# A change to a kernel

A Trainium2 kernel in raw Bass. Each change is traced through the code before it is run; then its result is given, and at the end why.

## The inputs

From the reference program:

~~~python
kernel_name = 'mk_flamingo_gated_d2_seqx_r8_3d5a85'
~~~

The reference program's inputs, by name, type and shape:

~~~text
x: float32 [4, 512, 128]
ctx_1024: float32 [4, 77, 128]
g_xattn: float32 [2]
g_ffn: float32 [2]
L0_xattn_ln_l_w: float32 [128]
L0_xattn_ln_l_b: float32 [128]
L0_xattn_ln_c_w: float32 [128]
L0_xattn_ln_c_b: float32 [128]
L0_xattn_Wq: float32 [128, 1024]
L0_xattn_Wkv: float32 [128, 2048]
L0_xattn_Wo: float32 [1024, 128]
L0_xattn_bo: float32 [128]
L0_ffn_gate_w: float32 [16, 128]
L0_ffn_gate_b: float32 [16]
L0_ffn_We1: float32 [16, 128, 64]
L0_ffn_be1: float32 [16, 64]
L0_ffn_We2: float32 [16, 64, 128]
L0_ffn_be2: float32 [16, 128]
L0_ffn_We3: float32 [16, 128, 64]
L0_ffn_be3: float32 [16, 64]
L0_ffn_ws1: float32 [128, 128]
L0_ffn_bs1: float32 [128]
L0_ffn_ws2: float32 [128, 128]
L0_ffn_bs2: float32 [128]
L0_ffn_ws3: float32 [128, 128]
L0_ffn_bs3: float32 [128]
L1_ffn_Wg: float32 [128, 8]
L1_ffn_alpha: float32 [8]
L1_ffn_ln_w: float32 [8, 128]
L1_ffn_ln_b: float32 [8, 128]
L1_ffn_fc1_w: float32 [8, 128, 512]
L1_ffn_fc1_b: float32 [8, 512]
L1_ffn_fc2_w: float32 [8, 512, 128]
L1_ffn_fc2_b: float32 [8, 128]
~~~

## The kernel

This version passes the check below. Parts that the changes do not touch are left out, as marked.

~~~python
from contextlib import ExitStack
import concourse.bass as bass
from concourse import mybir
ALU = mybir.AluOpType
ACT = mybir.ActivationFunctionType
AX = mybir.AxisListType
F32 = mybir.dt.float32
U32 = mybir.dt.uint32
F32R = mybir.dt.float32r
P = 128
B, N, D = 4, 512, 128
S = 77
W = 16
C = N // W
H, DH = 16, 64
# ... lines 16 to 19 left out
BIG = 1e30
KC = [128] * (HS // 128) + [HS % 128]
SCORE_HEADS = [6, 5, 5]
STEPS = S + C - 1
# ... lines 24 to 30 stand in the diff
I_COLS, I_CT, I_CLT, I_WQ, I_K, I_V, I_A, I_BT, I_B = 0, 1, 2, 3, 5, 13, 21, 37, 53
N_PREP = I_B + 3 * B
BY_ACT = [n < I_A or n % 2 == 0 for n in range(N_PREP)]
def emptied(n):
    acts = sum(BY_ACT[:n + 1])
# ... lines 36 to 38 left out
def build(nc, a, out, stage=9):
    ctx = ExitStack()
    with ctx:
        at = {}
        def sb(name, shape, dt=F32):
            at[name] = (nc.sbuf_base + 31) // 32 * 32
            return ctx.enter_context(nc.sbuf_tensor(name, shape, dt))
        def part(name, region, words, shape):
            return nc.alloc_sbuf_tensor_at(name, shape, F32R, offset=at[region] + 4 * words)
        def sem(name):
            return ctx.enter_context(nc.semaphore(name))
        X = sb("X", [P, W, D])
        Y = sb("Y", [P, W, D])
        Y2 = sb("Y2", [P, W, D])
        T1 = sb("T1", [P, W, P])
        T2 = sb("T2", [P, W, P])
        stats = sb("stats", [P, W, 6])
        lnw = sb("lnw", [P, 13, W])
        eps_col = sb("eps_col", [P, 1])
        unused = sb("unused", [P, 1])
        ident = sb("ident", [P, P])
# ... lines 60 to 64 left out
        tg = sb("tg", [P, 4])
# ... lines 66 to 69 left out
        cn = sb("cn", [S, B, D])
# ... lines 71 to 84 left out
        A = sb("A", [P, B, HS])
        R3 = sb("R3", [P, B * HS])
        BT = R3[:, :].rearrange("p (b n) -> p b n", b=B)
# ... lines 88 to 90 left out
        R4 = sb("R4", [P, len(KC) * N])
        PT = R4[:, :].rearrange("p (k n) -> p k n", k=len(KC))
# ... lines 93 to 178 left out
        base = r3(W, S)
        Bcv = Bc[:, :, :, :].rearrange("p b k d -> p (b k d)")
        Dsk = Bcv[:, 0:STEPS * ROWW].rearrange("p (t w) -> p t w", w=ROWW)
        Rh = Bcv[:, 1900:1900 + (STEPS + 1) * (W + 2)].rearrange("p (t w) -> p t w", w=W + 2)
        MH0 = R3o[0]
        mh = r3(STEPS, ROWW)
        du = R4[:, 0:STEPS * W].rearrange("p (t w) -> p t w", w=W)
        V = R4[:, STEPS * W:2 * STEPS * W].rearrange("p (t w) -> p t w", w=W)
        Vn_flat = base.rearrange("p w i -> p (w i)")
        Vn = Vn_flat.rearrange("p (i w) -> p i w", w=W)
        first = sb("first", [P, 1])
        block_last = sb("block_last", [P, 1])
        jj1 = sb("jj1", [P, W])
        jj2 = sb("jj2", [P, W])
        jrow = sb("jrow", [S, N])
# ... lines 194 to 202 stand in the diff
            return PS[0:parts, k, lo:lo + n]
        Dscr = nc.dram_tensor("Dscr", [P, PADROWS * ROWW], F32, kind="Internal").ap()
        Vscr = nc.dram_tensor("Vscr", [P, STEPS * W], F32, kind="Internal").ap()
        Dskew = bass.AP(Dscr.tensor, (C - 1) * ROWW,
                        [[C * PADROWS * ROWW, B], [(PADROWS - 1) * ROWW, C], [1, STEPS * ROWW]])
        Vskew = bass.AP(Vscr.tensor, 0, [[C * STEPS * W, B], [(STEPS + 1) * W, C], [1, S * W]])
        in_x, in_ctx, in_rows, in_wkv, in_wq, in_wo, in_small, in_e0, in_fc1, in_fc2 = map(sem, [
            "in_x", "in_ctx", "in_rows", "in_wkv", "in_wq", "in_wo", "in_small", "in_e0", "in_fc1", "in_fc2"])
        const0, consts, sel_ready, dve_consts = map(sem, ["const0", "consts", "sel_ready", "dve_consts"])
        ln_math, ln_var, ln_sqrt, ln_shift, ln_dve, ln_act = map(sem, [
            "ln_math", "ln_var", "ln_sqrt", "ln_shift", "ln_dve", "ln_act"])
        t_done, t_evac = map(sem, ["t_done", "t_evac"])
        prep_done, prep_act, prep_dve, misc_act, misc_dve = map(sem, [
            "prep_done", "prep_act", "prep_dve", "misc_act", "misc_dve"])
        lat_slot, b_slot, score_done, exp_done, softmax_step, pt_done, pt_free, pv_done, pv_free = map(sem, [
# ... lines 218 to 224 stand in the diff
        w0_hi, w0_lo, x0_lo_done = map(sem, ["w0_hi", "w0_lo", "x0_lo_done"])
# ... lines 226 to 239 stand in the diff
        N_ROWS_DMA = len(COL)
        N_SMALL = 6
        N_CONSTS = 1 + 4 * B + 3
# ... lines 243 to 253 stand in the diff
                   for w, w_hi, w_lo in ((we1, we1_hi, we1_lo), (we3, we3_hi, we3_lo), (we2, we2_hi, we2_lo))]
        def prep_out(n, copy):
            k = 2 + n % 4
            if n == I_COLS:
                copy(cols[:, 0:NROWS], bank(k, NROWS))
                return copy(cols[:, NROWS:NROWS + E0], bank(k, E0, lo=NROWS))
# ... lines 260 to 267 left out
            if n < I_B:
                dst, h = (A, n - I_A) if n < I_BT else (BT, n - I_BT)
                return copy(dst[:, :, S * h:S * h + S], bank(k, B * S).rearrange("p (b s) -> p b s", b=B))
            b, g = (n - I_B) // 3, (n - I_B) % 3
            src = PS[:, k, :].rearrange("p (k d) -> p k d", k=4)
            if g < 2:
# ... lines 274 to 279 stand in the diff
            for name, src, n in (("ln_l_w", "L0_xattn_ln_l_w", 0), ("ln_l_b", "L0_xattn_ln_l_b", 0),
                                 ("ln_c_w", "L0_xattn_ln_c_w", 0), ("ln_c_b", "L0_xattn_ln_c_b", 0),
                                 ("bo", "L0_xattn_bo", 0), ("bs1", "L0_ffn_bs1", 0), ("bs2", "L0_ffn_bs2", 0),
# ... lines 283 to 285 left out
                v = a[src]
# ... lines 287 to 292 left out
                sp.dma_start(rows[COL[name]:COL[name] + max(n, 1), :], v).then_inc(in_rows, 16)
            sp.dma_start(gate_rows[:, :], a["L0_ffn_gate_w"]).then_inc(in_small, 16)
            sp.dma_start(wq, a["L0_xattn_Wq"]).then_inc(in_wq, 16)
            sp.dma_start(we1[:, :, :], a["L0_ffn_We1"].rearrange("e d i -> d e i")).then_inc(in_e0, 16)
            sp.dma_start(we3[:, :, :], a["L0_ffn_We3"].rearrange("e d i -> d e i")).then_inc(in_e0, 16)
            sp.dma_start(we2[:, :, :], a["L0_ffn_We2"].rearrange("(q e) i d -> (e i) q d", e=2)).then_inc(in_e0, 16)
            for k in (0, LO):
                sp.dma_start(be2[k:k + E0, :], a["L0_ffn_be2"]).then_inc(in_e0, 16)
            sp.dma_start(ws1[:, :], a["L0_ffn_ws1"]).then_inc(in_e0, 16)
            sp.dma_start(ws2[:, :], a["L0_ffn_ws2"]).then_inc(in_e0, 16)
            sp.dma_start(ws3[:, :], a["L0_ffn_ws3"]).then_inc(in_e0, 16)
            sp.wait_ge(prep_done, N_PREP)
            sp.dma_start(fc1, a["L1_ffn_fc1_w"].rearrange("e d f -> d e f")).then_inc(in_fc1, 16)
            sp.dma_start(fc2, a["L1_ffn_fc2_w"].rearrange("e (f i) d -> i e f d", i=P)).then_inc(in_fc2, 16)
            sp.wait_ge(dtw_init, 1)
            sp.dma_start(Dscr[:, 0:(C - 1) * ROWW], bigrow).then_inc(d_stored, 16)
            sp.dma_start(Dscr[:, (C - 1 + S) * ROWW:PADROWS * ROWW], bigrow).then_inc(d_stored, 16)
            sp.wait_ge(cost_sqrt, 1)
            sp.dma_start(Dscr[:, (C - 1) * ROWW:(C - 1 + S) * ROWW],
                         Dt.rearrange("p t w -> p (t w)")).then_inc(d_stored, 16)
# ... lines 313 to 319 stand in the diff
            for g in range(4):
                sp.wait_ge(t_evac, 4 * T_OUT + g + 1)
                sp.dma_start(ov[:, 4 * g:4 * g + 4, :], X[:, 4 * g:4 * g + 4, :]).then_inc(stored, 16)
            sp.wait_ge(stored, 64)
        @block.gpsimd
        def _(g):
            g.memset(ident[:, :], 0.0).then_inc(const0, 1)
# ... lines 327 to 329 left out
            g.affine_select(out=ident[:, :], in_=ident[:, :], compare_op=ALU.not_equal, fill=1.0, base=0,
                            pattern=[[-1, P]], channel_multiplier=1).then_inc(consts, 1)
# ... lines 332 to 341 left out
            for b in range(B):
                q = slice(C * b, C * b + C)
                g.wait_ge(consts, 1 + 4 * b)
                g.affine_select(out=first[q, :], in_=first[q, :], compare_op=ALU.not_equal, fill=0.0, base=0,
                                pattern=[[0, 1]], channel_multiplier=1).then_inc(consts, 1)
                g.wait_ge(consts, 2 + 4 * b)
                g.affine_select(out=block_last[q, :], in_=block_last[q, :], compare_op=ALU.not_equal, fill=BIG,
                                base=-(C - 1), pattern=[[0, 1]], channel_multiplier=1).then_inc(consts, 1)
                g.wait_ge(consts, 3 + 4 * b)
                g.iota(jj1[q, :], pattern=[[2, W]], base=1, channel_multiplier=2 * W,
                       allow_small_or_imprecise_dtypes=True).then_inc(consts, 1)
                g.wait_ge(consts, 4 + 4 * b)
# ... lines 354 to 360 stand in the diff
            g.affine_select(out=low[:, :, :], in_=low[:, :, :], compare_op=ALU.is_gt, fill=0.0, base=0,
                            pattern=[[1, 4], [-1, 4]], channel_multiplier=0).then_inc(consts, 1)
            for k in range(2):
# ... lines 364 to 366 left out
                g.affine_select(out=v, in_=v, compare_op=ALU.not_equal, fill=1.0, base=-LO * k,
                                pattern=[[-2, E0 // 2], [-1, 2], [0, F0]], channel_multiplier=1).then_inc(sel_ready, 1)
                g.affine_select(out=sel1_words[:, :, :], in_=sel1_words[:, :, :], compare_op=ALU.not_equal, fill=1.0,
                                base=-LO * k, pattern=[[-1, E1], [0, P]], channel_multiplier=1).then_inc(sel_ready, 1)
# ... lines 371 to 375 left out
            def lat_copy(n, b, j):
                g.tensor_copy(latb[:, j, :].rearrange("p (w c) -> p w c", c=C),
                              T1[:, 4 * j:4 * j + 4, bass.ds(b * C, C)]).then_inc(lat_slot, 1)
            for j in range(4):
                g.wait_ge(t_evac, 4 * T_LAT + j + 1)
# ... lines 381 to 391 left out
            for n, (w, w_hi, w_lo) in enumerate(SPLIT0):
                g.wait_ge(w0_hi, n + 1)
                g.tensor_tensor(w_lo, w, w_hi.bitcast(F32), ALU.subtract).then_inc(w0_lo, 1)
            for k in range(4):
                r = slice(4 * k, 4 * k + 4)
                g.wait_ge(t_evac, 4 * T_E0 + k + 1)
                g.tensor_tensor(x0_lo[:, r, :], T1[:, r, :], x0_hi[:, r, :].bitcast(F32), ALU.subtract).then_inc(x0_lo_done, 1)
            g.wait_ge(be2_split, 2)
            g.wait_ge(sel_ready, 9)
            g.tensor_tensor(be2_lo[0:E0, :], be2[0:E0, :], be2_hi[0:E0, :].bitcast(F32), ALU.subtract).then_inc(be2_split, 1)
            g.wait_ge(b1_done, 1)
# ... lines 403 to 421 stand in the diff
            for e in range(E1):
                g.wait_ge(fc_hi, E1 + e + 1)
                g.tensor_tensor(fc2_lo[:, e, :, :], fc2[:, e, :, :], fc2_hi[:, e, :, :].bitcast(F32),
                                ALU.subtract).then_inc(fc_lo, 1)
            for k in range(4):
                r = slice(4 * k, 4 * k + 4)
                g.wait_ge(t_evac, 4 * T_E1 + k + 1)
                g.tensor_tensor(x1_lo[:, r, :], T2[:, r, :], x1_hi[:, r, :].bitcast(F32), ALU.subtract).then_inc(x1_lo_done, 1)
        @block.vector
        def _(v):
            v.memset(vals[:, S:S + 1], 2.0 * N).then_inc(dve_consts, 1)
# ... lines 433 to 439 left out
            def ln_step(ins):
                ins.then_inc(ln_math, 1)
# ... lines 442 to 444 left out
            def ln_statistics(k, src, n, ready, forms, parts=P):
                for w in range(n):
                    ready(w)
                    ins = v.bn_stats(stats[0:parts, w, :], src[:, w, :])
                ln_step(ins)
                ln_so_far()
                q = lnw[0:parts, :, 0:n]
                st = stats[0:parts, 0:n, :]
                v.tensor_tensor(q[:, 1, :], st[:, :, 1], st[:, :, 4], ALU.subtract)
                v.tensor_tensor(q[:, 0, :], st[:, :, 1], st[:, :, 4], ALU.add)
                ln_step(v.tensor_tensor(q[:, 2, :], st[:, :, 2], st[:, :, 5], ALU.add))
                ln_so_far()
                ln_step(v.scalar_tensor_tensor(out=q[:, 4, :], in0=q[:, 1, :], scalar=0.25, in1=q[:, 1, :],
                                               op0=ALU.mult, op1=ALU.mult))
                v.tensor_scalar(q[:, 3, :], q[:, 0, :], 0.5, None, ALU.mult)
                ln_so_far()
                ln_step(v.scalar_tensor_tensor(out=q[:, 5, :], in0=q[:, 2, :], scalar=1.0 / D, in1=q[:, 4, :],
                                               op0=ALU.mult, op1=ALU.add))
                ln_so_far()
                f = len(forms)
                for i, (scale, shift) in enumerate(forms):
                    ins = v.tensor_scalar(q[:, 6 + i, :], q[:, 5, :], scale, shift, ALU.mult, ALU.add)
                ins.then_inc(ln_var, 1)
                var, root, rstd = q[:, 6:6 + f, :], q[:, 8:8 + f, :], q[:, 10:10 + f, :]
                v.wait_ge(ln_sqrt, k + 1)
                ln_step(v.reciprocal(rstd, root))
                ln_so_far()
                ln_step(v.scalar_tensor_tensor(out=root, in0=rstd, scalar=-0.5, in1=var, op0=ALU.mult, op1=ALU.mult))
                ln_so_far()
                ln_step(v.tensor_tensor(root, root, rstd, ALU.mult))
                ln_so_far()
# ... lines 476 to 490 stand in the diff
                    x4 = X[:, 4 * g:4 * g + 4, :]
                    v.tensor_tensor(x4, bank(g % 2).rearrange("p (w d) -> p w d", w=4), x4, ALU.add).then_inc(t_evac, 1)
            v.wait_ge(in_ctx, 16)
            ln_statistics(LN_CTX, cn[:, :, :], B, lambda w: None, ONE_NORM, S)
# ... lines 495 to 501 stand in the diff
                v.tensor_scalar(T1[:, 4 * g:4 * g + 4, :], bank(g % 2).rearrange("p (w n) -> p w n", w=4),
                                col("ln_l_w"), col("ln_l_b"), ALU.mult, ALU.add).then_inc(t_evac, 1)
            for n in range(I_A, N_PREP):
# ... lines 505 to 508 left out
            v.tensor_tensor(bs2g[:, :], col("bs2"), tg[:, 2:3], ALU.mult).then_inc(misc_dve, 1)
            def softmax(n, j):
# ... lines 511 to 515 left out
                v.tensor_reduce(sums[:, 0, :], eh, AX.X, ALU.add).then_inc(softmax_step, 1)
# ... lines 517 to 519 left out
                v.tensor_tensor(eh, eh, sums[:, 1, :].unsqueeze(2).to_broadcast([P, H, S]), ALU.mult
                                ).then_inc(softmax_step, 1)
            def attention(b, last):
# ... lines 523 to 528 left out
                v.tensor_scalar(T2[:, :, bass.ds(b * C, C)], bank(6).rearrange("p (w c) -> p w c", w=W),
                                col("bo"), tg[:, 0:1], ALU.add, ALU.mult).then_inc(pv_free, 1)
            softmax(0, 0)
            softmax(1, 1)
            with v.Fori(0, B - 1) as b:
                attention(b, False)
# ... lines 535 to 541 stand in the diff
                r[0] += 1
            def so_far():
                v.wait_ge(route, r[0])
            def per_token(x, n):
                return x.unsqueeze(2).to_broadcast([P, W, n])
            def top_two(values, n):
                for w in range(W):
                    ins = v.max(top[:, w, :], values[:, w, :])
                did(ins)
                so_far()
                for w in range(W):
                    ins = v.max_index(topi[:, w, :], top[:, w, :], values[:, w, :])
                did(ins)
# ... lines 555 to 557 left out
                ie = iota_e[:, 0:n].unsqueeze(1).to_broadcast([P, W, n])
# ... lines 559 to 619 left out
            def glu_unit(b, u):
# ... lines 621 to 623 left out
                v.scalar_tensor_tensor(out=glu[:, u % 3, :], in0=bank(3 + u % 3),
                                       scalar=col("be3", u - 1) if u else col("bs3"), in1=silu[:, u % 3, :],
                                       op0=ALU.add, op1=ALU.mult).then_inc(glu0, 1)
            def block0(b, last):
                for u in range(9):
                    if u:
                        v.wait_ge(cb0, 8 * b + u)
                        v.wait_ge(glu0, 9 * b + u + 4)
                        v.tensor_tensor(glu[:, u % 3, :], glu[:, u % 3, :], bank(7), ALU.mult).then_inc(scaled0, 1)
# ... lines 633 to 635 left out
                    v.tensor_tensor(glu_lo[:, u % 3, :], glu[:, u % 3, :], glu_hi[:, u % 3, :].bitcast(F32),
                                    ALU.subtract).then_inc(glu_lo_done, 1)
# ... lines 638 to 640 left out
            block0(B - 1, True)
            add_back(T_X2)
            v.memset(mh[:, :, W:ROWW], BIG)
            v.memset(Rh[:, 0, :], BIG)
# ... lines 645 to 651 stand in the diff
            v.tensor_reduce(bb, Y2[:, :, :], AX.X, ALU.add).then_inc(cost_step, 1)
            v.wait_ge(cost_step, 2)
            v.tensor_tensor(base, aab.unsqueeze(1).to_broadcast([P, W, S]), bb.unsqueeze(2).to_broadcast([P, W, S]),
                            ALU.add).then_inc(cost_step, 1)
            v.wait_ge(cost_step, 3)
            v.tensor_copy(Dt[:, :, W:ROWW], block_last[:, :].unsqueeze(1).to_broadcast([P, S, 1]))
            for k, (lo, hi) in enumerate(COST_BANKS):
                v.wait_ge(cost_mm, k + 1)
                v.scalar_tensor_tensor(out=Dt[:, :, lo:hi].rearrange("p i w -> p w i"),
                                       in0=bank(2 + k, (hi - lo) * S).rearrange("p (w i) -> p w i", i=S), scalar=-2.0,
                                       in1=base[:, lo:hi, :], op0=ALU.mult, op1=ALU.add).then_inc(cost_step, 1)
# ... lines 663 to 667 left out
            shift = [C - 1] + list(range(C - 1))
            for t in range(STEPS):
                if t:
                    v.wait_ge(row_done, t)
                    v.stream_shuffle(Rh[:, t + 1, 0:1], Rh[:, t, W + 1:W + 2], shift)
                v.tensor_tensor(mh[:, t, 0:W], Rh[:, t, 1:1 + W], Rh[:, t, 0:W], ALU.min).then_inc(pre_done, 1)
# ... lines 674 to 679 stand in the diff
            v.wait_ge(v_loaded, 16)
            for n, i in enumerate(range(S - 1, -1, -1)):
                v.scalar_tensor_tensor(out=pick[:, :], in0=jj2[:, :], scalar=vals[:, i + 1:i + 2], in1=Vn[:, i, :],
                                       op0=ALU.is_le, op1=ALU.mult).then_inc(back, 1)
                v.wait_ge(back, 3 * n + 1)
                v.tensor_reduce(pickm[:, :], pick[:, :], AX.X, ALU.max).then_inc(back, 1)
                v.wait_ge(back, 3 * n + 2)
                v.tensor_reduce(vals[:, i:i + 1], pickm[:, :].to_broadcast([P, C]), AX.X, ALU.max,
# ... lines 688 to 704 stand in the diff
            so_far()
            top_two(lg1, E1)
            did(v.tensor_tensor(small[:, 0, :], top[:, :, 1], top[:, :, 0], ALU.subtract))
            v.wait_ge(route_exp, 2)
            did(v.tensor_scalar(small[:, 2, :], small[:, 1, :], 1.0, None, ALU.add))
# ... lines 710 to 712 left out
            did(v.tensor_tensor(small[:, 4, :], small[:, 1, :], small[:, 3, :], ALU.mult))
            so_far()
            v.tensor_tensor(oh1[:, :, 0:E1], oh1[:, :, 0:E1], per_token(small[:, 3, :], E1), ALU.mult)
            did(v.tensor_tensor(oh2[:, :, 0:E1], oh2[:, :, 0:E1], per_token(small[:, 4, :], E1), ALU.mult))
            so_far()
            did(v.tensor_tensor(oh1[:, :, 0:E1], oh1[:, :, 0:E1], oh2[:, :, 0:E1], ALU.add))
            so_far()
            did(v.tensor_tensor(comb[:, :, 0:E1], oh1[:, :, 0:E1],
                                alpha[:, :].unsqueeze(1).to_broadcast([P, W, E1]), ALU.mult))
# ... lines 722 to 728 left out
            def block1(b, last):
                acc = T1[:, bass.ds(4 * b, 4), :].rearrange("p w n -> p (w n)")
                for u in range(3, 35):
                    if not (last and u > 31):
                        gelu_low(b, u)
                    e, step = (u - 4) // 4, u % 4
# ... lines 735 to 754 left out
            for g in range(4):
                v.wait_ge(t_done, 4 * T_OUT + g + 1)
                x4 = X[:, 4 * g:4 * g + 4, :]
                v.scalar_tensor_tensor(out=x4, in0=bank(g % 2).rearrange("p (w d) -> p w d", w=4), scalar=tg[:, 3:4],
                                       in1=x4, op0=ALU.mult, op1=ALU.add).then_inc(t_evac, 1)
        @block.scalar
        def _(s):
            s.dma_start(X[:, :, :], xv).then_inc(in_x, 16)
# ... lines 763 to 773 left out
                return cols[:, COL[name] + k:COL[name] + k + 1]
            s.wait_ge(const0, 3)
            def bring(function):
                s.activation(unused[:, :], eps_col[:, :], function)
# ... lines 778 to 789 stand in the diff
                if BY_ACT[n]:
                    s.wait_ge(prep_done, n + 1)
                    if n == I_CLT:
                        s.wait_ge(prep_act, 1)
                        s.activation(clT, bank(2 + n % 4, B * S), ACT.Identity, bias=col("ln_c_b"),
                                     scale=col("ln_c_w")).then_inc(prep_act, 1)
                    else:
# ... lines 797 to 803 stand in the diff
            s.activation(tg[:, :], gains[:, :], ACT.Tanh).then_inc(misc_act, 1)
            bring(ACT.Exp)
            def exps(n, jj):
                s.wait_ge(pt_done, 3 * n + 3)
                h0 = 0
                for k, nh in enumerate(SCORE_HEADS):
                    s.wait_ge(score_done, 3 * n + k + 1)
                    s.activation(Et[:, jj % 4, h0 * S:(h0 + nh) * S], bank(2 + (3 * jj + k) % 4, nh * S), ACT.Exp,
                                 scale=DH ** -0.5).then_inc(exp_done, 1)
                    h0 += nh
            def weights_out(n, b, j):
                for g in range(3):
# ... lines 816 to 819 left out
                    src = PS[:, (3 * j + g) % 2, :].rearrange("p (k n) -> p k n", k=4)
                    if g < 2:
                        s.activation(PT[:, k0:k0 + 4, P * j:P * j + P], src, ACT.Copy).then_inc(pt_free, 1)
                    else:
                        s.activation(PT[:, 8, P * j:P * j + P], src[:, 0, :], ACT.Copy)
                        s.activation(PT[0:KC[9], 9, P * j:P * j + P], src[0:KC[9], 1, :], ACT.Copy).then_inc(pt_free, 1)
# ... lines 826 to 835 left out
            def t_copy(k, dst):
                for g in range(4):
                    s.wait_ge(t_done, 4 * k + g + 1)
                    s.activation(dst[:, 4 * g:4 * g + 4, :], bank(g % 2).rearrange("p (w n) -> p w n", w=4),
                                 ACT.Copy).then_inc(t_evac, 1)
            s.wait_ge(in_e0, 16 * 8)
            for w, w_hi, _ in SPLIT0:
                s.activation(w_hi, w, ACT.Copy).then_inc(w0_hi, 1)
            s.wait_ge(sel_ready, 9)
            for k in (0, LO):
# ... lines 846 to 852 stand in the diff
                    s.wait_ge(t_done, 4 * k + g + 1)
                    src = bank(g % 2).rearrange("p (w n) -> p w n", w=4)
                    s.activation(full[:, 4 * g:4 * g + 4, :], src, ACT.Copy)
                    s.activation(high[:, 4 * g:4 * g + 4, :], src, ACT.Copy).then_inc(t_evac, 1)
            def comb_high(layer, n):
                for g, k in enumerate(COMB_BANKS):
                    s.wait_ge(combT_done, 4 * layer + g + 1)
                    s.activation(combT[0:n, N * g:N * g + N], bank(k, parts=n), ACT.Copy).then_inc(comb_hi, 1)
            s.wait_ge(b_slot, B)
            t_copy_split(T_E0, T1, x0_hi)
            s.wait_ge(route, 2)
            s.activation(pr, scr, ACT.Exp).then_inc(route_exp, 1)
            bring(ACT.Silu)
            comb_high(0, E0)
            def silu_unit(b, u):
                s.wait_ge(up0, 9 * b + u + 1)
                u = u % 9
                s.activation(silu[:, u % 3, :], bank(u % 3), ACT.Silu,
                             bias=col("be1", u - 1) if u else col("bs1")).then_inc(silu0, 1)
# ... lines 872 to 879 left out
            def block0(b, last):
# ... lines 881 to 887 left out
                s.activation(T2[:, bass.ds(4 * b, 4), :], bank(6).rearrange("p (w n) -> p w n", w=4), ACT.Identity,
                             bias=bs2g[:, :], scale=tg[:, 2:3]).then_inc(acc0, 1)
# ... lines 890 to 894 left out
            glu_high(0, 0)
            with s.Fori(0, B - 1) as b:
                block0(b, False)
# ... lines 898 to 904 stand in the diff
            s.wait_ge(cost_step, 7)
            s.activation(Dt[:, :, 0:W], Dt[:, :, 0:W], ACT.Sqrt).then_inc(cost_sqrt, 1)
            for e in range(E1):
# ... lines 908 to 925 stand in the diff
            bring(ACT.Gelu_apprx_tanh)
            comb_high(1, E1)
            def gelu_unit(b, u):
# ... lines 929 to 931 left out
                s.activation(gelu[:, u % 4, :], bank(u % 4), ACT.Gelu_apprx_tanh, bias=b1c[:, u:u + 1]).then_inc(gelu1, 1)
# ... lines 933 to 943 left out
        def _(pe):
# ... lines 945 to 948 left out
            def t_set(k, src, ready, after=None):
                for g in range(4):
                    n = 4 * k + g
                    if n > 1:
                        pe.wait_ge(t_evac, n - 1)
                    for w in range(4 * g, 4 * g + 4):
                        ready(w)
                        ins = pe.transpose(bank(g % 2, P, lo=P * (w % 4)), src[:, w, :], ident[:, :])
                    ins.then_inc(t_done, 1)
                    if after and g:
# ... lines 959 to 964 stand in the diff
                def group(g):
                    pe.wait_ge(t_evac, 4 * k + g + 1)
                    for w in range(4 * g, 4 * g + 4):
                        ins = pe.matmul(bank(7, n, lo=n * w), T1[:, w, :], weights, start=True, stop=True)
                    if g == 3:
                        ins.then_inc(logits_done, 1)
                return group
            def transpose_comb(n):
                for g, k in enumerate(COMB_BANKS):
                    for q in range(4):
                        ins = pe.transpose(bank(k, P, n, P * q), comb[:, 4 * g + q, 0:n], ident[:, :])
                    ins.then_inc(combT_done, 1)
# ... lines 977 to 992 left out
            for b in range(B):
                ins = pe.transpose(bank(3, S, lo=S * b), cn[:, b, :], ident[0:S, 0:S])
            ins.then_inc(prep_done, 1)
            pe.wait_ge(ln_dve, B)
            for b in range(B):
                ins = pe.transpose(bank(4, S, lo=S * b), cln[:, b, :], ident[0:S, 0:S])
            ins.then_inc(prep_done, 1)
            pe.wait_ge(in_wq, 16)
            for g in range(2):
                k = item(I_WQ + g)
                for q in range(4):
                    ins = pe.transpose(bank(k, P, lo=P * q), wq[:, P * (4 * g + q):P * (4 * g + q + 1)], ident[:, :])
# ... lines 1005 to 1025 left out
            for b in range(B):
                for g, ks in enumerate(B_GROUPS):
                    k = item(I_B + 3 * b + g)
                    for q in ks:
                        ins = pe.transpose(bank(k, P, KC[q], P * (q % 4)), BT[:, b, P * q:P * q + KC[q]], ident[:, :])
# ... lines 1031 to 1044 left out
            def transpose_weights(n, j):
                pe.wait_ge(softmax_step, 4 * n + 4)
                for g, ks in enumerate(B_GROUPS):
                    pe.wait_ge(pt_free, 3 * n + g + 1)
                    for q in ks:
                        ins = pe.transpose(bank((3 * j + g) % 2, P, KC[q], P * (q % 4)),
                                           Et[:, j, P * q:P * q + KC[q]], ident[:, :])
                    ins.then_inc(pt_done, 1)
            def attention(b, last):
# ... lines 1054 to 1060 left out
                for q, kc in enumerate(KC):
                    ins = pe.matmul(bank(6), Bs[0:kc, q, :], PT[0:kc, q, :], start=(q == 0), stop=(q == len(KC) - 1))
# ... lines 1063 to 1120 left out
            for b in range(B):
                ins = pe.matmul(PS[C * b:C * b + C, 5, 0:S], ones[:, :], csq[:, b, :], start=True, stop=True)
            ins.then_inc(aab_done, 1)
            t_set(T_DTW, Y, normed(LN_DTW))
            pe.wait_ge(t_evac, 4 * T_DTW + 4)
            for k, (lo, hi) in enumerate(COST_BANKS):
                for w in range(lo, hi):
                    for b in range(B):
                        ins = pe.matmul(PS[C * b:C * b + C, 2 + k, S * (w - lo):S * (w - lo) + S],
                                        T1[:, w, C * b:C * b + C], cT[:, b, :], start=True, stop=True)
                ins.then_inc(cost_mm, 1)
            pe.wait_ge(in_fc1, 16)
            for e in range(E1):
                for f in range(4):
                    ins = pe.matmul(bank(7, 1, lo=4 * e + f), fc1[:, e, P * f:P * f + P],
                                    cols[:, COL["ln_b"] + e:COL["ln_b"] + e + 1], start=True, stop=True)
            ins.then_inc(b1_done, 1)
            pe.wait_ge(back, 3 * S)
            pe.wait_ge(dve_consts, 1)
            pe.transpose(bank(2, P, S), vals[:, 0:S], ident[:, :])
# ... lines 1141 to 1151 stand in the diff
                n = 32 * b + u
                if u > 31:
                    b, u = b + 1, u - 32
                e, f = u // 4, slice(P * (u % 4), P * (u % 4) + P)
# ... lines 1156 to 1159 left out
            def block1(b, last):
                for u in range(32):
# ... lines 1162 to 1165 left out
                    if f == 0:
                        pe.matmul(bank(6 + e % 2), sel1[:, e, :], combT[:, bass.ds(b * N, N)],
# ... lines 1168 to 1202 left out
~~~

## The check

Each version is built for the chip and then run in the instruction-level simulator with its race detector on. The run must end, and the outputs must be finite and agree with the reference within bounds. A version can fail by a data race, a semaphore race, a deadlock, NaN or inf, wrong values, a read of memory that it has not written, or a refusal by the build. The simulator fills memory that was never written with NaN and refuses most reads of bytes that still belong to an earlier tile.

## Change 1, to the kernel above

~~~diff
--- before.py
+++ after.py
@@ -24,7 +24,7 @@
 ROWW = W + 1
 PADROWS = S + 2 * (C - 1)
 E_HI, E_LO = 59874.14171519782, 1.670170079024566e-05
-CHOICE = [(0, 27), (27, 54), (54, 81), (81, STEPS)]
+CHOICE = [(0, 32), (32, 64), (64, 92), (92, STEPS)]
 R_COMB0, R_EXP1, R_L1 = 22, 6, 12
 LO = 32
 NROWS = 80
@@ -194,9 +194,10 @@
         vals = sb("vals", [P, S + 1])
         pick = sb("pick", [P, W])
         pickm = sb("pickm", [P, 1])
-        vcol = sb("vcol", [S, 2, P])
+        vcol = sb("vcol", [S, 2, B])
         Mb = R3[0:S, MH0:MH0 + 4 * N].rearrange("p (b n) -> p b n", b=B)
-        mge = R4[0:S, 0:4 * N].rearrange("p (b n) -> p b n", b=B)
+        away = R4[0:S, 0:4 * N].rearrange("p (b n) -> p b n", b=B)
+        span = sb("span", [S, 2, B])
         bigrow = Bcv[:, 4096:4096 + (C - 1) * ROWW]
         PS = ctx.enter_context(nc.psum_tensor("PS", [P, 8, 512], F32))
         def bank(k, n=512, parts=P, lo=0):
@@ -218,7 +219,7 @@
             "lat_slot", "b_slot", "score_done", "exp_done", "softmax_step", "pt_done", "pt_free", "pv_done", "pv_free"])
         logits_done, route, route_exp, combT_done, comb_hi, comb_lo = map(sem, [
             "logits_done", "route", "route_exp", "combT_done", "comb_hi", "comb_lo"])
-        be2_split = sem("be2_split")
+        be2_split, choice_dve, last_choice = map(sem, ["be2_split", "choice_dve", "last_choice"])
         b1_done, b1_out, fc1_scaled = map(sem, ["b1_done", "b1_out", "fc1_scaled"])
         up0, silu0, glu0, cb0, scaled0, glu_hi_done, glu_lo_done, down0, acc0 = map(sem, [
             "up0", "silu0", "glu0", "cb0", "scaled0", "glu_hi_done", "glu_lo_done", "down0", "acc0"])
@@ -226,14 +227,15 @@
         fc_hi, fc_lo, x1_lo_done = map(sem, ["fc_hi", "fc_lo", "x1_lo_done"])
         aab_done, cost_mm, cost_step, cost_sqrt, sq_done = map(sem, [
             "aab_done", "cost_mm", "cost_step", "cost_sqrt", "sq_done"])
-        choice_pool, al_evac, vcol_out = map(sem, ["choice_pool", "al_evac", "vcol_out"])
+        choice_pool, al_used, vcol_out, away_done = map(sem, [
+            "choice_pool", "al_used", "vcol_out", "away_done"])
         d_stored, d_loaded, v_stored, v_loaded = map(sem, ["d_stored", "d_loaded", "v_stored", "v_loaded"])
         dtw_init, row_done, pre_done, choice = map(sem, ["dtw_init", "row_done", "pre_done", "choice"])
         back, vcol_done, mask_done, al_done = map(sem, ["back", "vcol_done", "mask_done", "al_done"])
         up1, gelu1, cb1, cbs1, gelu_hi_done, gelu_lo_done, down1, y1_used, acc1 = map(sem, [
             "up1", "gelu1", "cb1", "cbs1", "gelu_hi_done", "gelu_lo_done", "down1", "y1_used", "acc1"])
         stored = sem("stored")
-        T_LAT, T_X1, T_E0, T_X2, T_DTW, T_X3, T_G1, T_E1, T_OUT = range(9)
+        T_LAT, T_X1, T_E0, T_X2, T_DTW, T_G1, T_E1, T_OUT = range(8)
         block = ctx.enter_context(nc.Block())
         xv = a["x"].rearrange("b (c w) d -> (b c) w d", w=W)
         ov = out.rearrange("b (c w) d -> (b c) w d", w=W)
@@ -243,11 +245,13 @@
         COST_BANKS = [(0, 6), (6, 12), (12, 16)]
         B_GROUPS = [range(0, 4), range(4, 8), range(8, 10)]
         COMB_BANKS = [2, 5, 6, 7]
-        LN_CTX, LN_LAT, LN_E0, LN_DTW, LN_G1, LN_E1 = range(6)
+        LN_CTX, LN_LAT, LN_E0, LN_DTW, LN_G1 = range(5)
+        LN_BY_ACT = [w for w in range(W) if w % 3 == 1]
+        LN_BY_DVE = [w for w in range(W) if w % 3 != 1]
         def ln_wait(eng, k, w=W - 1):
-            eng.wait_ge(ln_dve, B + W // 2 * (k - 1) + w // 2 + 1)
+            eng.wait_ge(ln_dve, B + len(LN_BY_DVE) * (k - 1) + sum(q <= w for q in LN_BY_DVE))
             if w > 0:
-                eng.wait_ge(ln_act, W // 2 * (k - 1) + (w + 1) // 2)
+                eng.wait_ge(ln_act, len(LN_BY_ACT) * (k - 1) + sum(q <= w for q in LN_BY_ACT))
         SPLIT0 = [(w[:, :], w_hi[:, :], w_lo[:, :])
                   for w, w_hi, w_lo in ((ws1, ws1_hi, ws1_lo), (ws3, ws3_hi, ws3_lo), (ws2, ws2_hi, ws2_lo))]
         SPLIT0 += [(w[:, :, :], w_hi[:, :, :], w_lo[:, :, :])
@@ -274,6 +278,20 @@
                 return copy(Bc[:, b, 4 * g:4 * g + 4, :], src)
             copy(Bc[:, b, 8, :], src[:, 0, :])
             return copy(Bc[0:KC[9], b, 9, :], src[0:KC[9], 1, :])
+        def choices(eng, n, step, k, done):
+            lo, hi = CHOICE[n]
+            r = slice(lo, hi)
+            eng.wait_ge(row_done, hi)
+            eng.tensor_tensor(du[:, r, :], Rh[:, r, 1:1 + W], Rh[:, r, 0:W], ALU.subtract).then_inc(step, 1)
+            eng.tensor_tensor(V[:, r, :], Rh[:, lo + 1:hi + 1, 0:W], mh[:, r, 0:W], ALU.subtract).then_inc(step, 1)
+            eng.wait_ge(step, k + 2)
+            eng.tensor_scalar(du[:, r, :], du[:, r, :], 0.0, None, ALU.is_lt).then_inc(step, 1)
+            eng.tensor_scalar(V[:, r, :], V[:, r, :], 0.0, None, ALU.is_ge).then_inc(step, 1)
+            eng.wait_ge(step, k + 4)
+            eng.tensor_tensor(du[:, r, :], du[:, r, :], jj1[:, :].unsqueeze(1).to_broadcast([P, hi - lo, W]),
+                              ALU.add).then_inc(step, 1)
+            eng.wait_ge(step, k + 5)
+            eng.tensor_tensor(V[:, r, :], V[:, r, :], du[:, r, :], ALU.mult).then_inc(done, 1)
         @block.sync
         def _(sp):
             sp.dma_start(cn[:, :, :], a["ctx_1024"].rearrange("b s d -> s b d")).then_inc(in_ctx, 16)
@@ -313,7 +331,10 @@
             sp.wait_ge(d_stored, 48)
             sp.dma_start(Dsk.rearrange("p t w -> p (t w)"), Dskew).then_inc(d_loaded, 16)
             for n, (lo, hi) in enumerate(CHOICE):
-                sp.wait_ge(choice, n + 1)
+                if n < len(CHOICE) - 1:
+                    sp.wait_ge(choice, n + 1)
+                else:
+                    sp.wait_ge(last_choice, 1)
                 sp.dma_start(Vscr[:, lo * W:hi * W], V[:, lo:hi, :].rearrange("p t w -> p (t w)")).then_inc(v_stored, 16)
             sp.wait_ge(v_stored, 16 * len(CHOICE))
             sp.dma_start(Vn_flat, Vskew).then_inc(v_loaded, 16)
@@ -354,7 +375,7 @@
                 g.iota(jj2[q, :], pattern=[[2, W]], base=2, channel_multiplier=2 * W,
                        allow_small_or_imprecise_dtypes=True).then_inc(consts, 1)
             g.wait_ge(consts, 1 + 4 * B)
-            g.iota(jrow[:, :], pattern=[[2, N]], base=2, channel_multiplier=0,
+            g.iota(jrow[:, :], pattern=[[4, N]], base=4, channel_multiplier=0,
                    allow_small_or_imprecise_dtypes=True).then_inc(consts, 1)
             g.iota(iota_e[:, :], pattern=[[1, E0]], base=0, channel_multiplier=0,
                    allow_small_or_imprecise_dtypes=True).then_inc(consts, 1)
@@ -403,19 +424,8 @@
             for e in range(E1):
                 g.tensor_scalar(fc1[:, e, :], fc1[:, e, :], cols[:, COL["ln_w"] + e:COL["ln_w"] + e + 1], 1.0,
                                 ALU.mult, ALU.mult).then_inc(fc1_scaled, 1)
-            for n, (lo, hi) in enumerate(CHOICE):
-                g.wait_ge(row_done, hi)
-                r = slice(lo, hi)
-                g.tensor_tensor(du[:, r, :], Rh[:, r, 1:1 + W], Rh[:, r, 0:W], ALU.subtract).then_inc(choice_pool, 1)
-                g.tensor_tensor(V[:, r, :], Rh[:, lo + 1:hi + 1, 0:W], mh[:, r, 0:W], ALU.subtract).then_inc(choice_pool, 1)
-                g.wait_ge(choice_pool, 5 * n + 2)
-                g.tensor_scalar(du[:, r, :], du[:, r, :], 0.0, None, ALU.is_lt).then_inc(choice_pool, 1)
-                g.tensor_scalar(V[:, r, :], V[:, r, :], 0.0, None, ALU.is_ge).then_inc(choice_pool, 1)
-                g.wait_ge(choice_pool, 5 * n + 4)
-                g.tensor_tensor(du[:, r, :], du[:, r, :], jj1[:, :].unsqueeze(1).to_broadcast([P, hi - lo, W]),
-                                ALU.add).then_inc(choice_pool, 1)
-                g.wait_ge(choice_pool, 5 * n + 5)
-                g.tensor_tensor(V[:, r, :], V[:, r, :], du[:, r, :], ALU.mult).then_inc(choice, 1)
+            for n in range(len(CHOICE) - 1):
+                choices(g, n, choice_pool, 5 * n, choice)
             for e in range(E1):
                 g.wait_ge(fc_hi, e + 1)
                 g.tensor_tensor(fc1_lo[:, e, :], fc1[:, e, :], fc1_hi[:, e, :].bitcast(F32), ALU.subtract).then_inc(fc_lo, 1)
@@ -476,15 +486,14 @@
                 ln_step(v.scalar_tensor_tensor(out=rstd, in0=root, scalar=1.5, in1=rstd, op0=ALU.add, op1=ALU.mult))
                 ln_so_far()
             def ln_apply(src, dst, ws, i=0, parts=P):
-                if parts == P:
-                    v.scalar_tensor_tensor(out=lnw[:, 12 if i == 0 else 5, :], in0=lnw[:, 3, :], scalar=-1.0,
-                                           in1=lnw[:, 10 + i, :], op0=ALU.mult, op1=ALU.mult).then_inc(ln_shift, 1)
+                if ws is LN_BY_DVE:
+                    v.scalar_tensor_tensor(out=lnw[:, 12, :], in0=lnw[:, 3, :], scalar=-1.0, in1=lnw[:, 10, :],
+                                           op0=ALU.mult, op1=ALU.mult).then_inc(ln_shift, 1)
                 for w in ws:
                     v.tensor_scalar(dst[:, w, :], src[:, w, :], lnw[0:parts, 3, w:w + 1],
                                     lnw[0:parts, 10 + i, w:w + 1], ALU.subtract, ALU.mult).then_inc(ln_dve, 1)
             ONE_NORM = [(1.0, EPS)]
             TWO_NORMS = [(1.0 + EPS, EPS * EPS)]
-            EVEN = range(0, W, 2)
             def add_back(k):
                 for g in range(4):
                     v.wait_ge(t_done, 4 * k + g + 1)
@@ -495,7 +504,7 @@
             ln_apply(cn[:, :, :], cln, range(B), parts=S)
             v.wait_ge(in_x, 16)
             ln_statistics(LN_LAT, X, W, lambda w: None, TWO_NORMS)
-            ln_apply(X, Y, EVEN)
+            ln_apply(X, Y, LN_BY_DVE)
             v.wait_ge(prep_act, 1)
             for g in range(4):
                 v.wait_ge(t_done, 4 * T_LAT + g + 1)
@@ -535,7 +544,7 @@
             attention(B - 1, True)
             add_back(T_X1)
             ln_statistics(LN_E0, X, W, lambda w: v.wait_ge(t_evac, 4 * T_X1 + w // 4 + 1), ONE_NORM)
-            ln_apply(X, Y, EVEN)
+            ln_apply(X, Y, LN_BY_DVE)
             r = [0]
             def did(ins):
                 ins.then_inc(route, 1)
@@ -645,7 +654,7 @@
             v.memset(Rh[:, 1, 0:1], BIG)
             v.memset(bigrow, BIG).then_inc(dtw_init, 1)
             ln_statistics(LN_DTW, X, W, lambda w: v.wait_ge(t_evac, 4 * T_X2 + w // 4 + 1), ONE_NORM)
-            ln_apply(X, Y, EVEN)
+            ln_apply(X, Y, LN_BY_DVE)
             v.wait_ge(aab_done, 1)
             v.tensor_copy(aab, bank(5, S)).then_inc(cost_step, 1)
             v.wait_ge(sq_done, 1)
@@ -674,6 +683,7 @@
                 v.wait_ge(pre_done, t + 1)
                 v.tensor_tensor_scan(Rh[:, t + 1, 1:2 + W], mh[:, t, :], Dsk[:, t, :],
                                      Rh[:, t + 1, 0:1] if t else first[:, :], ALU.min, ALU.add).then_inc(row_done, 1)
+            choices(v, len(CHOICE) - 1, choice_dve, 0, last_choice)
             v.wait_ge(b1_done, 1)
             v.tensor_tensor(b1c[:, :], bank(7, 32), cols[:, COL["fc1_b"]:COL["fc1_b"] + 32], ALU.add
                             ).then_inc(b1_out, 1)
@@ -688,17 +698,24 @@
                                 apply_transpose=True).then_inc(back, 1)
                 v.wait_ge(back, 3 * n + 3)
             v.wait_ge(vcol_done, 1)
-            v.tensor_copy(vcol[:, :, :], bank(2, 2 * P, S).rearrange("p (k n) -> p k n", k=2)).then_inc(vcol_out, 1)
+            ends = bank(2, 2 * P, S).rearrange("p (k b c) -> p k b c", k=2, b=B)
+            v.tensor_copy(vcol[:, :, :], ends[:, :, :, 0]).then_inc(vcol_out, 1)
             v.wait_ge(vcol_out, 1)
+            v.scalar_tensor_tensor(out=span[:, 0, :], in0=vcol[:, 0, :], scalar=-1.0, in1=vcol[:, 1, :],
+                                   op0=ALU.mult, op1=ALU.subtract).then_inc(vcol_out, 1)
+            v.tensor_tensor(span[:, 1, :], vcol[:, 1, :], vcol[:, 0, :], ALU.subtract).then_inc(vcol_out, 1)
+            v.wait_ge(vcol_out, 3)
             for b in range(B):
-                v.tensor_scalar(mge[:, b, :], jrow[:, :], vcol[:, 0, C * b:C * b + 1], None, ALU.is_ge).then_inc(vcol_out, 1)
-                v.wait_ge(vcol_out, 2 + b)
-                v.scalar_tensor_tensor(out=Mb[:, b, :], in0=jrow[:, :], scalar=vcol[:, 1, C * b:C * b + 1],
-                                       in1=mge[:, b, :], op0=ALU.is_le, op1=ALU.mult).then_inc(mask_done, 1)
-            add_back(T_X3)
-            ln_statistics(LN_G1, X, W, lambda w: v.wait_ge(t_evac, 4 * T_X3 + w // 4 + 1), ONE_NORM + TWO_NORMS)
-            ln_apply(X, Y, EVEN)
-            ln_apply(X, Y2, EVEN, 1)
+                v.wait_ge(away_done, b + 1)
+                v.tensor_scalar(Mb[:, b, :], away[:, b, :], span[:, 1, b:b + 1], None, ALU.is_le).then_inc(mask_done, 1)
+            for k in range(4):
+                v.wait_ge(al_done, k + 1)
+                x4 = X[:, 4 * k:4 * k + 4, :]
+                v.scalar_tensor_tensor(out=x4, in0=bank(3 + k).rearrange("p (w d) -> p w d", w=4), scalar=tg[:, 1:2],
+                                       in1=x4, op0=ALU.mult, op1=ALU.add).then_inc(al_used, 1)
+            ln_statistics(LN_G1, X, W, lambda w: v.wait_ge(al_used, w // 4 + 1), ONE_NORM + TWO_NORMS)
+            ln_apply(X, Y, LN_BY_DVE)
+            ln_apply(X, Y2, range(W), 1)
             v.wait_ge(logits_done, 2)
             lg1 = scr[:, :, 0:E1]
             did(v.tensor_copy(lg1, bank(7, W * E1).rearrange("p (w e) -> p w e", w=W)))
@@ -778,12 +795,11 @@
             def ln_root(k, f=1, n=W, parts=P):
                 s.wait_ge(ln_var, k + 1)
                 s.activation(lnw[0:parts, 8:8 + f, 0:n], lnw[0:parts, 6:6 + f, 0:n], ACT.Sqrt).then_inc(ln_sqrt, 1)
-            def ln_odd(src, dst, i=0, count=None):
-                s.wait_ge(ln_shift, count)
-                for w in range(1, W, 2):
-                    c = 12 if i == 0 else 5
-                    s.activation(dst[:, w, :], src[:, w, :], ACT.Identity, bias=lnw[:, c, w:w + 1],
-                                 scale=lnw[:, 10 + i, w:w + 1]).then_inc(ln_act, 1)
+            def ln_apply(k, src, dst):
+                s.wait_ge(ln_shift, k)
+                for w in LN_BY_ACT:
+                    s.activation(dst[:, w, :], src[:, w, :], ACT.Identity, bias=lnw[:, 12, w:w + 1],
+                                 scale=lnw[:, 10, w:w + 1]).then_inc(ln_act, 1)
             bring(ACT.Sqrt)
             ln_root(LN_CTX, n=B, parts=S)
             for n in range(N_PREP):
@@ -797,7 +813,7 @@
                         prep_out(n, lambda o, i: s.activation(o, i, ACT.Copy)).then_inc(prep_act, 1)
                 if n == I_CLT:
                     ln_root(LN_LAT)
-                    ln_odd(X, Y, count=1)
+                    ln_apply(LN_LAT, X, Y)
                     s.wait_ge(prep_act, 2)
                     s.activation(csq[:, :, :], cT[:, :, :], ACT.Square).then_inc(misc_act, 1)
             s.wait_ge(in_small, 16 * N_SMALL)
@@ -846,7 +862,7 @@
                 s.activation(be2_hi[k:k + E0, :], be2[k:k + E0, :], ACT.Copy).then_inc(be2_split, 1)
             bring(ACT.Sqrt)
             ln_root(LN_E0)
-            ln_odd(X, Y, count=2)
+            ln_apply(LN_E0, X, Y)
             bring(ACT.Exp)
             def t_copy_split(k, full, high):
                 for g in range(4):
@@ -898,7 +914,7 @@
             block0(B - 1, True)
             bring(ACT.Sqrt)
             ln_root(LN_DTW)
-            ln_odd(X, Y, count=3)
+            ln_apply(LN_DTW, X, Y)
             t_copy(T_DTW, T1)
             ln_wait(s, LN_DTW)
             s.activation(Y2[:, :, :], Y[:, :, :], ACT.Square).then_inc(sq_done, 1)
@@ -908,18 +924,18 @@
                 s.wait_ge(fc1_scaled, e + 1)
                 s.activation(fc1_hi[:, e, :], fc1[:, e, :], ACT.Copy).then_inc(fc_hi, 1)
             s.wait_ge(in_fc2, 16)
-            s.wait_ge(choice, len(CHOICE))
+            s.wait_ge(choice, len(CHOICE) - 1)
+            s.wait_ge(last_choice, 1)
             for e in range(E1):
                 s.activation(fc2_hi[:, e, :, :], fc2[:, e, :, :], ACT.Copy).then_inc(fc_hi, 1)
             for b in range(B):
-                s.wait_ge(al_done, b + 1)
-                s.activation(T2[:, :, C * b:C * b + C], bank(3 + b).rearrange("p (c w) -> p w c", w=W), ACT.Identity,
-                             scale=tg[:, 1:2]).then_inc(al_evac, 1)
+                s.wait_ge(vcol_out, 3)
+                s.activation(away[:, b, :], jrow[:, :], ACT.Abs, bias=span[:, 0, b:b + 1]).then_inc(away_done, 1)
+            bring(ACT.Sqrt)
             ln_root(LN_G1, 2)
-            ln_odd(X, Y, count=4)
-            ln_odd(X, Y2, 1, count=5)
+            ln_apply(LN_G1, X, Y)
+            t_copy(T_G1, T1)
             bring(ACT.Exp)
-            t_copy(T_G1, T1)
             t_copy_split(T_E1, T2, x1_hi)
             s.wait_ge(route, R_COMB0 + R_EXP1)
             s.activation(small[:, 1, :], small[:, 0, :], ACT.Exp).then_inc(route_exp, 1)
@@ -959,6 +975,9 @@
                         after(g - 1)
                 if after:
                     after(3)
+            def warm(n):
+                for _ in range(n):
+                    pe.matmul(bank(7, P), ident[:, :], ident[:, :], start=True, stop=True)
             def normed(k):
                 return lambda w: ln_wait(pe, k, w)
             def logits(k, weights, n):
@@ -1141,11 +1160,15 @@
             pe.transpose(bank(2, P, S, P), vals[:, 1:S + 1], ident[:, :]).then_inc(vcol_done, 1)
             for b in range(B):
                 pe.wait_ge(mask_done, b + 1)
-                pe.matmul(bank(3 + b), cn[:, b, :], Mb[:, b, :], start=True, stop=True).then_inc(al_done, 1)
-            pe.wait_ge(al_evac, B)
-            t_set(T_X3, T2, lambda w: None)
+                for w in range(W):
+                    mask = Mb[:, b, :].rearrange("p (c w) -> p c w", w=W)[:, :, w]
+                    ins = pe.matmul(PS[C * b:C * b + C, 3 + w // 4, P * (w % 4):P * (w % 4) + P], mask, cn[:, b, :],
+                                    start=True, stop=True)
+                    if b == B - 1 and w % 4 == 3:
+                        ins.then_inc(al_done, 1)
+            warm(10)
             t_set(T_G1, Y, normed(LN_G1), logits(T_G1, wg1[:, :], E1))
-            t_set(T_E1, Y2, normed(LN_E1))
+            t_set(T_E1, Y2, lambda w: pe.wait_ge(ln_dve, B + 4 * len(LN_BY_DVE) + w + 1))
             pe.wait_ge(fc_lo, 2 * E1)
             pe.wait_ge(x1_lo_done, 4)
             def up_unit1(b, u, before_last=None):
~~~

### Trace

1. The diff by hunk.
   - `CHOICE` becomes (0,32), (32,64), (64,92), (92,STEPS).
   - `vcol` shrinks to [S,2,B]. `away` takes `mge`'s place in R4. `span` is added.
   - Semaphores `choice_dve`, `last_choice`, `al_used` and `away_done` come in, `al_evac` goes. `T_X3` goes, so T_G1, T_E1, T_OUT = 5, 6, 7.
   - LN columns split by w % 3 into `LN_BY_ACT` and `LN_BY_DVE`; `ln_wait` is recounted and `LN_E1` goes.
   - `choices` becomes a helper: three parts on gpsimd, the last on vector. SP waits `last_choice` for the last store.
   - `jrow` becomes 4n+4.
   - Vector: new mask arithmetic, and X is updated straight from banks 3 to 6.
   - Scalar: `ln_apply`, `away`, and the `al_evac` block leaves.
   - PE: 64 alignment matmuls into banks 3 to 6, `warm(10)` into bank 7, and a new wait for T_E1.

2. LN counts. W = 16, so `LN_BY_ACT` = 1, 4, 7, 10, 13 (5) and `LN_BY_DVE` has 11.
   - At k=1: w=0 needs ln_dve 4+0+1=5. w=1 needs ln_dve 5 and ln_act 1. w=8 needs ln_dve 4+6=10 (0,2,3,5,6,8) and ln_act 3. w=15 needs 15 and 5.
   - The vector engine walks its list in rising w, so each count covers the column and those before it. The DTW call starts from 4+22, after LAT and E0 have each added 11.
   - T_E1 waits `B + 4 * len(LN_BY_DVE) + w + 1`, which is 49 at w=0. LN_CTX gives 4, four applies give 44, and the Y2 pass over `range(W)` starts at 49. The numbers agree.

3. `ln_shift`. Is an increment lost where `ws` is not `LN_BY_DVE`? The ctx call and the Y2 call add none. LAT, E0, DTW and G1 give 1, 2, 3, 4. Scalar waits `s.wait_ge(ln_shift, k)` with k = 1, 2, 3, 4, which matches. Row 12 holds -mean*rstd. At G1, rows 10 and 11 hold the two rstd forms; the Y2 pass uses row 11 with mean row 3.

4. Transpose numbering. T_DTW=4 ends at t_evac 20.
   - T_G1 starts at n=20 and waits 19, then scalar `t_copy(T_G1, T1)` makes 24. `t_copy_split(T_E1, ...)` makes 28 and T_OUT makes 32 on vector.
   - Pool's T_E1 wait and SP's T_OUT wait use the names. The removed T_X3 producer and its vector evacuation leave together.
   - T1 is overwritten by scalar only after a T_G1 `t_done`, which PE issues after its cost matmuls. Matmuls complete in program order, as the Trainium skill's TensorE page says.

5. Choices. STEPS = 77+32-1 = 108.
   - Pool n=0,1,2 uses `choice_pool` bases 0, 5, 10, with five increments each before `done`. The first trip waits 2, 4, 5; the last waits 12, 14, 15.
   - Vector runs (92,108) with base 0 on its own semaphore. `row_done` 108 comes from its last scan, so it cannot block.
   - Rh has 109 rows and `lo + 1:hi + 1` ends at 109. Every mh and Rh row is written.
   - SP waits `choice` 1, 2, 3 and then `last_choice`. Scalar waits `choice` 3 and `last_choice` 1. No wait on a fourth `choice` is left in the printed lines.

6. Does the moved work close a cycle? Vector does its choices before waiting `b1_done`, which PE issues on `in_fc1` before waiting `back`. Pool's choices need `row_done`, and stand behind Pool's wait for `b1_done`. Scalar's fc1_hi needs `fc1_scaled`, which Pool issues before its choices. SP's `v_loaded` follows all four stores. No cycle.

7. `away` lies in R4[0:77, 0:2048], over du (0 to 1728) and the start of V (1728 on). Can scalar write it while Pool, vector or the DMA still reads?
   - Scalar waits `choice` 3 and `last_choice`, so Pool's and vector's du reads are finished.
   - Scalar waits `vcol_out` 3. Vector reaches that after `v.wait_ge(v_loaded, 16)`, which SP starts after `v_stored` 64. The store reads are therefore over. Ordered.

8. `jrow` now has scalar as reader, where vector read it before. Who orders Pool's iota before it? `vcol_out` carries vector's history, and the old vector mask read jrow. The vector wait on `consts` is in left-out lines. Scalar also waits `sel_ready` 9, from Pool instructions later in that queue. The printed lines show no gap.

9. Mask arithmetic. `ends` is bank 2, 77 by 256, seen as (k,b,c); c=0 picks column 32b, as the old `C * b` did.
   - span0 = -v0-v1 and span1 = v1-v0. `away` = |4n+4-v0-v1|; the test is <= v1-v0.
   - With j=2n+2 this says v0 <= j <= v1, the old condition. All values are small integers, exact in fp32.
   - RAW: wait 1 before span, wait 3 before vector and scalar use it, `away_done` b+1 before each mask. The bias is [77,1] at partition 0, legal for ACTIVATE.

10. Alignment matmuls. Mb[:, b] viewed (c w) with w fixed is [77,32], step 16 along the partition. cn[:, b, :] is [77,128]. The output is partitions 32b to 32b+31, bank 3+w//4, 128 columns.
    - First: b=0, w=0, bank 3, columns 0 to 127. Middle: b=2, w=9, bank 5, columns 128 to 255. Last: b=3, w=15, bank 6, columns 384 to 511, partitions 96 to 127.
    - Token c*16+w lands at partition 32b+c, slot w, which is X's layout.
    - `start=True` clears bits of the whole bank quadrant, but nothing accumulates there, so the data stay.

11. Does vector read a bank PE still writes? `al_done` rises at b=3 with w=3, 7, 11, 15, when every write to bank 3, 4, 5, 6 in turn has been issued, and matmuls complete in order. PE then writes later banks only. The nearest earlier readers are vector's cost and aab reads, and scalar's block0 read of bank 6; all precede `mask_done`, scalar's through the T_X2 and DTW chain.

12. `warm(10)` writes bank 7, columns 0 to 127. Vector's `b1c` read of bank 7 is the nearest reader. Vector is strict FIFO, and the masks that PE waited for come after that read, with own-semaphore waits between. Logits overwrite bank 7 from the same PE queue before `logits_done`. Closed.

13. X update: each group waits `al_done` k+1 and raises `al_used`; bn_stats waits `al_used` w//4+1. Scalar reads X after `ln_shift` 4. One PSUM input per instruction, and tg was already read by vector in attention. PE reuses banks 3 to 6 only after T_G1's ln_dve waits, behind these reads.

14. Space shrinks: vcol drops from 1024 to 32 bytes per partition and span adds 32. Three semaphores net are added.

15. Forecast: no fault found. The riskiest new access is scalar's write of `away` over du and V, closed by `choice`, `last_choice` and `vcol_out`. The residue is the unprinted `consts` wait on vector.

Verdict before the run: it passes the check (chance of passing: 87 in 100).

### Result

The version passed the check.

## Why change 1 passed

A near version failed with a semaphore race:

~~~text
SemaphoreRace: DVE (I-1650) increments semaphore 178:choice from 3 to 4 and is not ordered after SP (I-117)'s wait for it >= 1, which can be met by Pool (I-330) (incremented it to 1) and also by this update: on hardware the wait may pass after either.
~~~

From that version to this one:

~~~diff
--- before.py
+++ after.py
@@ -220,5 +220,5 @@
         logits_done, route, route_exp, combT_done, comb_hi, comb_lo = map(sem, [
             "logits_done", "route", "route_exp", "combT_done", "comb_hi", "comb_lo"])
-        be2_split, choice_dve = sem("be2_split"), sem("choice_dve")
+        be2_split, choice_dve, last_choice = map(sem, ["be2_split", "choice_dve", "last_choice"])
         b1_done, b1_out, fc1_scaled = map(sem, ["b1_done", "b1_out", "fc1_scaled"])
         up0, silu0, glu0, cb0, scaled0, glu_hi_done, glu_lo_done, down0, acc0 = map(sem, [
@@ -279,5 +279,5 @@
             copy(Bc[:, b, 8, :], src[:, 0, :])
             return copy(Bc[0:KC[9], b, 9, :], src[0:KC[9], 1, :])
-        def choices(eng, n, step, k):
+        def choices(eng, n, step, k, done):
             lo, hi = CHOICE[n]
             r = slice(lo, hi)
@@ -292,5 +292,5 @@
                               ALU.add).then_inc(step, 1)
             eng.wait_ge(step, k + 5)
-            eng.tensor_tensor(V[:, r, :], V[:, r, :], du[:, r, :], ALU.mult).then_inc(choice, 1)
+            eng.tensor_tensor(V[:, r, :], V[:, r, :], du[:, r, :], ALU.mult).then_inc(done, 1)
         @block.sync
         def _(sp):
@@ -332,5 +332,8 @@
             sp.dma_start(Dsk.rearrange("p t w -> p (t w)"), Dskew).then_inc(d_loaded, 16)
             for n, (lo, hi) in enumerate(CHOICE):
-                sp.wait_ge(choice, n + 1)
+                if n < len(CHOICE) - 1:
+                    sp.wait_ge(choice, n + 1)
+                else:
+                    sp.wait_ge(last_choice, 1)
                 sp.dma_start(Vscr[:, lo * W:hi * W], V[:, lo:hi, :].rearrange("p t w -> p (t w)")).then_inc(v_stored, 16)
             sp.wait_ge(v_stored, 16 * len(CHOICE))
@@ -423,5 +426,5 @@
                                 ALU.mult, ALU.mult).then_inc(fc1_scaled, 1)
             for n in range(len(CHOICE) - 1):
-                choices(g, n, choice_pool, 5 * n)
+                choices(g, n, choice_pool, 5 * n, choice)
             for e in range(E1):
                 g.wait_ge(fc_hi, e + 1)
@@ -681,5 +684,5 @@
                 v.tensor_tensor_scan(Rh[:, t + 1, 1:2 + W], mh[:, t, :], Dsk[:, t, :],
                                      Rh[:, t + 1, 0:1] if t else first[:, :], ALU.min, ALU.add).then_inc(row_done, 1)
-            choices(v, len(CHOICE) - 1, choice_dve, 0)
+            choices(v, len(CHOICE) - 1, choice_dve, 0, last_choice)
             v.wait_ge(b1_done, 1)
             v.tensor_tensor(b1c[:, :], bank(7, 32), cols[:, COL["fc1_b"]:COL["fc1_b"] + 32], ALU.add
@@ -922,5 +925,6 @@
                 s.activation(fc1_hi[:, e, :], fc1[:, e, :], ACT.Copy).then_inc(fc_hi, 1)
             s.wait_ge(in_fc2, 16)
-            s.wait_ge(choice, len(CHOICE))
+            s.wait_ge(choice, len(CHOICE) - 1)
+            s.wait_ge(last_choice, 1)
             for e in range(E1):
                 s.activation(fc2_hi[:, e, :, :], fc2[:, e, :, :], ACT.Copy).then_inc(fc_hi, 1)
~~~

The easiest place to break was the split of `choices` over two engines. Pool computes parts 0, 1 and 2; vector computes (92, 108). SP stores a part of V after each `sp.wait_ge(choice, n + 1)`, so a count must name one part.

It does, because the helper takes `done`. Pool's calls pass `choice`; vector's is `choices(v, len(CHOICE) - 1, choice_dve, 0, last_choice)`. SP waits `last_choice` for the last store, and scalar waits for `choice` at `len(CHOICE) - 1` and `last_choice` at 1.

In the near version the helper ended with `.then_inc(choice, 1)` for both engines. The message names DVE I-1650 raising `choice` from 3 to 4, not ordered after SP I-117's wait for >= 1, which Pool I-330 also meets. Vector needs only `row_done` 108 and its own `choice_dve`, so nothing holds its increment until SP has passed that wait, or until Pool has made the increment which that wait counts. If vector came first, SP could store V[:, 0:32] before Pool wrote it (not run). The rule: a wait must not be open to another engine's increment that it does not count and that is ordered neither after the wait nor after the increments it counts.

The other large reuse, `away` over du and V, is held by scalar's `vcol_out` 3, which follows vector's wait on `v_loaded`.

On a chip. No chip run of this version is shown, and a pass in the simulator leaves that open.

The trace in hindsight. The forecast was right. Step 5 decided it in part: it listed SP's waits on `choice` 1, 2, 3 and `last_choice`, and saw no fourth `choice`, but tested deadlock and bounds, not whether two engines could meet one wait. Step 15 ranked `away` as riskiest instead; step 7 closes that correctly. Recounts hold: 11 and 5 columns, 49 for T_E1, 12, 14, 15 for Pool's last part, three semaphores net. Step 8 rested on the left-out vector wait on `consts`, and its `sel_ready` argument used Pool queue order, with no wait of scalar on `consts` printed. The pass settles that doubt for the checker only.

To carry over. When a loop that counts on one semaphore is split over two engines, check that each increment a wait on it does not count is ordered after that wait or after the increments the wait counts, and, where a new semaphore is added, that every waiter, here SP and scalar, follows the new semaphore.
